# A change to a kernel

A Trainium2 kernel in raw Bass. Each change is traced through the code before it is run; then its result is given, and at the end why.

## The inputs

From the reference program:

~~~python
kernel_name = 'mk_audio_tower_d4_tok_audfeat512_r4_7ce488'
~~~

The reference program's inputs, by name, type and shape:

~~~text
x: float32 [4, 750, 128]
L0_tok_weight: float32 [128, 384]
L0_tok_bias: float32 [128]
L0_attn_expand: float32 [128, 544]
L0_attn_project: float32 [256, 128]
L0_attn_position_bias_mult: float32 []
L0_ffn_gfc1_w: float32 [128, 128]
L0_ffn_gfc1_b: float32 [128]
L0_ffn_gfc2_w: float32 [8, 128]
L0_ffn_gfc2_b: float32 [8]
L0_ffn_W1: float32 [512, 128]
L0_ffn_b1: float32 [512]
L0_ffn_W2: float32 [128, 512]
L0_ffn_b2: float32 [128]
L0_ffn_ln_g: float32 [128]
L0_ffn_ln_b: float32 [128]
L0_ffn_tv_W1: float32 [8, 512, 128]
L0_ffn_tv_b1: float32 [8, 512]
L0_ffn_tv_W2: float32 [8, 128, 512]
L0_ffn_tv_b2: float32 [8, 128]
L0_ffn_tv_ln_g: float32 [8, 128]
L0_ffn_tv_ln_b: float32 [8, 128]
L1_attn_Wq: float32 [128, 128]
L1_attn_bq: float32 [128]
L1_attn_Wk: float32 [128, 128]
L1_attn_bk: float32 [128]
L1_attn_Wv: float32 [128, 128]
L1_attn_bv: float32 [128]
L1_attn_Wo: float32 [128, 128]
L1_attn_bo: float32 [128]
L1_ffn_gate_Wk: float32 [128, 128]
L1_ffn_gate_bk: float32 [128]
L1_ffn_expert_queries: float32 [8, 128]
L1_ffn_Wqkv: float32 [8, 384, 128]
L1_ffn_bqkv: float32 [8, 384]
L1_ffn_Wo: float32 [8, 128, 128]
L1_ffn_bo: float32 [8, 128]
L1_ffn_g1: float32 [8, 128]
L1_ffn_be1: float32 [8, 128]
L1_ffn_W1: float32 [8, 512, 128]
L1_ffn_bf1: float32 [8, 512]
L1_ffn_W2: float32 [8, 128, 512]
L1_ffn_bf2: float32 [8, 128]
L1_ffn_g2: float32 [8, 128]
L1_ffn_be2: float32 [8, 128]
L2_attn_Wq: float32 [128, 128]
L2_attn_Wk: float32 [128, 128]
L2_attn_Wv: float32 [128, 128]
L2_attn_W1: float32 [16, 256]
L2_attn_b1: float32 [16]
L2_attn_W2: float32 [1, 16]
L2_attn_b2: float32 [1]
L2_ffn_attn_w: float32 [128, 1]
L2_ffn_attn_b: float32 [1]
L2_ffn_gate_w: float32 [128, 8]
L2_ffn_gate_b: float32 [8]
L2_ffn_w1: float32 [8, 128, 512]
L2_ffn_b1: float32 [8, 512]
L2_ffn_w2: float32 [8, 512, 128]
L2_ffn_b2: float32 [8, 128]
L3_attn_Wq: float32 [1024, 128]
L3_attn_Wk: float32 [1024, 128]
L3_attn_Wv: float32 [1024, 128]
L3_attn_Wo: float32 [128, 1024]
L3_ffn_gate_w: float32 [128, 8]
L3_ffn_gate_b: float32 [8]
L3_ffn_w1: float32 [8, 128, 256]
L3_ffn_b1: float32 [8, 256]
L3_ffn_w2: float32 [8, 256, 128]
L3_ffn_b2: float32 [8, 128]
~~~

## The kernel

This version passes the check below. Parts that the changes do not touch are left out, as marked.

~~~python
from contextlib import ExitStack, contextmanager
import concourse.bass as bass
from concourse import mybir
F32 = mybir.dt.float32
BF16 = mybir.dt.bfloat16
ALU = mybir.AluOpType
ACT = mybir.ActivationFunctionType
X = mybir.AxisListType.X
XY = mybir.AxisListType.XY
B, T_IN, D = 4, 750, 128
CONTEXT = 3
T = T_IN - CONTEXT + 1
P = 128
NT = (T + P - 1) // P
TP = NT * P
H0 = 3 * P
HALVES = ((0, H0), (H0, T))
E = 8
QK0 = 16
HD = D // E
F = 512
FT = F // P
F3 = 256
WINDOW = 128
PAD = WINDOW // 2
# ... lines 26 to 29 left out
W1_Q, W1_K, W1_V, W1_O, W1_BIAS, W1_END = 0, 128, 256, 384, 1536, 1545
WQ_BIAS, WQ_END = 384, 386
WR_O, WR_UP, WR_DOWN, WR_BIAS, WR_NORM, WR_END = 0, 128, 640, 1154, 1159, 1161
# ... lines 33 to 52 left out
    at, out = 0, {}
# ... lines 54 to 57 left out
CONST_AT, CONST_END = offsets(CONST)
# ... lines 59 to 78 left out
class Tally:
    def __init__(self, engine, per_turn):
        self.engine, self.per_turn, self.n, self.loops = engine, per_turn, {}, []
    def now(self, name):
        value = self.n.get(name, 0)
        for register, loop in self.loops:
            per = self.per_turn.get((self.engine, loop, name), 0)
            if per:
                value = register * per + value
        return value
    def take(self, name, count=1):
        self.n[name] = self.n.get(name, 0) + count
        return self.now(name)
    @contextmanager
    def loop(self, eng, name, turns, entered):
        before = dict(self.n)
        eng.sem_inc(entered, 1)
        with eng.Fori(0, turns) as i:
# ... lines 97 to 99 left out
        for key, n in list(self.n.items()):
            per = n - before.get(key, 0)
            self.per_turn[(self.engine, name, key)] = per
            self.n[key] = before.get(key, 0) + turns * per
def key_tiles(n):
    return list(range((n + P - 1) // P))
class Attention:
    def __init__(self, units, keys, scale, mask=None, product_mask=None, additive=False):
        self.units, self.keys, self.scale, self.mask = units, keys, scale, mask
        self.product_mask, self.additive = product_mask, additive
def causal_keys(tile):
    return min((tile + 1) * P, T)
LAYER0 = Attention(NT, lambda u: causal_keys(u % NT), 0.25, "rel")
LAYER1 = Attention(NT, lambda u: 2 * P, float(D) ** -0.5, product_mask="band")
LAYER2 = Attention(NT, lambda u: T, 1.0, additive=True)
LAYER3 = Attention(NT, lambda u: causal_keys(u % NT), float(D) ** -0.5, product_mask="diagonal")
Q_PARTS, K_PARTS = (0, 0, 1, 0, 1, 2), (0, 1, 0, 2, 1, 0)
STACK = len(Q_PARTS) * HD
SHIFT = 2
# ... lines 119 to 130 stand in the diff
        for i in range(HALF):
            yield "peak", 0, 0, i
            if i == 9:
                yield from [("keys", 1, i) for i in range(4)]
        for i in range(LEAD):
            yield "peak", 0, 1, i
            if i == 1:
                yield "shift", 0, 0
        return
    now, before, after, keys = e < E, e > 0, e + 1 < E, e + 2 < E
    peaks = [("peak", e, 1, i) for i in range(LEAD, HALF)] if now else []
    if after:
        peaks += [("peak", e + 1, 0, i) for i in range(HALF)] + [("peak", e + 1, 1, i) for i in range(LEAD)]
    peaks = iter(peaks)
    def ahead():
        for step in peaks:
            yield step
            return
# ... lines 149 to 195 stand in the diff
            if step[0] == "ahead":
                yield from ahead()
# ... lines 198 to 205 stand in the diff
    return ap if n <= 512 else ap.rearrange("p (a n) -> p a n", a=2)
def audio_tower(nc, A, per_turn):
    with ExitStack() as ctx:
        def sb(name, shape, dt=F32):
            return ctx.enter_context(nc.sbuf_tensor(name, shape, dt))
        S = {name: ctx.enter_context(nc.semaphore(name)) for name in SEMAPHORES}
        ps = ctx.enter_context(nc.psum_tensor("ps", [P, 8, 512], F32))
        const = sb("const", [P, CONST_END])
        rows = sb("rows", [P, ROWS_END])
# ... lines 215 to 221 stand in the diff
        h = sb("h", [P, NT, D])
        xn = sb("xn", [P, NT, D])
        x1 = sb("x1", [P, NT, D])
        y = sb("y", [P, NT, D])
        att = sb("att", [P, NT, D])
        xnT = sb("xnT", [P, TPAD])
        attT = sb("attT", [P, TP])
        QT = sb("QT", [P, 2, TP])
        KT = sb("KT", [P, 2, TP])
        V = sb("V", [P, NT + 1, D])
        hid = sb("hid", [P, FT, TP])
        masked = sb("masked", [P, 2, TP])
        probs = sb("probs", [P, 2, TP])
        probsT = sb("probsT", [P, 6, P])
        merged = sb("merged", [P, 2 * F])
        merged_b1 = sb("merged_b1", [P, FT])
# ... lines 238 to 252 left out
        parts = sb("parts", [P, 2, 3, TP], BF16)
        q_stack0 = sb("q_stack", [P, E, TP], BF16)
        k_stack0 = sb("k_stack", [STACK + SHIFT, E, TP], BF16)
        maskb = sb("maskb", [P, 3 * P], BF16)
        identb = sb("identb", [P, P], BF16)
        V32_0 = sb("V32", [P, NT, E, PLACE])
# ... lines 259 to 276 left out
        STACK_COLS, V_COLS = E * TP // 2, NT * E * PLACE
# ... lines 278 to 280 left out
        shift_rows = shared[:, 2 * STACK_COLS + V_COLS:2 * STACK_COLS + V_COLS + TP // 2].bitcast(BF16)
        q_stack, k_stack, V32 = (q_stack0, q_stack1), (k_stack0, k_stack1), (V32_0, V32_1)
# ... lines 283 to 289 left out
        xT_ = xnT[:, PAD:PAD + TP]
        onerow = const[0:1, CONST_AT["ones"][0]:CONST_AT["ones"][0] + P]
        def row(ap):
            return ap[0:1]
        def tile_of(ap, t):
            return ap[:, t * P:(t + 1) * P]
        def flat(ap):
            return ap[:, :, :].rearrange("p t d -> p (t d)")
        def wrow_of(r):
            return wrow[:, r * P:(r + 1) * P]
# ... lines 300 to 307 stand in the diff
            return min(P, T - j * P)
        def tanh_ring(i):
            return hid[:, i % 4, :] if i % 4 < 2 else masked[:, i % 4 - 2, :]
        def mask_ap(spec, u):
            n = spec.keys(u)
            at = CONST_AT[spec.mask][0] + (NT - 1 - u % NT) * P
            return cut(const[:, at:at + n], n)
        block = ctx.enter_context(nc.Block())
        @block.sync
        def _(sp):
            n = Tally("sync", per_turn)
            sp.dma_start(const[:, :], A["const"]).then_inc(S["consts_loaded"], 16)
            sp.dma_start(rows[:, :], A["rows"].broadcast_to([P, ROWS_END])).then_inc(S["consts_loaded"], 16)
            sp.dma_start(flat(hid)[:, 0:2 * E * P], A["merge_rows"].broadcast_to([P, 2 * E * P]))\
                .then_inc(S["consts_loaded"], 16)
            sp.sem_inc(S["h_free"], 1)
            def load(src, at, k):
                sp.wait_ge(S["wts_free"], n.take("wts_free"))
                sp.dma_start(wts[:, k, 0:src.shape[2]], src[at, :, :]).then_inc(S[f"wts_loaded{k}"], 16)
# ... lines 327 to 335 stand in the diff
                for part in range(3):
                    sp.wait_ge(S["parts_ready"], n.take("parts_ready"))
                    for i, (stack, order) in enumerate(((q_stack, Q_PARTS), (k_stack, K_PARTS))):
                        for g in range(len(order)):
                            if order[g] == part:
                                sp.dma_start(stack[x % 2][g * HD:(g + 1) * HD, :, 0:T], parts[:, i, part, 0:T])\
                                    .then_inc(S["stacks_loaded"], 16)
            def experts():
                for e in range(-1, E + 1):
                    if 1 <= e < E - 1:
                        stacks(e + 1)
                    for what, *at in expert_steps(e):
                        n.take("ring_done", ENTRIES.get(what, 0))
                        if what == "values" and at[1] == 1:
                            if e < 0:
                                stacks(0)
                            if at[0] + 1 < E:
                                sp.wait_ge(S["ring_done"], n.now("ring_done"))
                                load_wq(at[0] + 1)
                        elif what == "shift":
                            x, g = at
                            sp.wait_ge(S["ring_done"], n.now("ring_done"))
                            sp.dma_start(q_stack[x % 2][STACK:STACK + SHIFT, GROUP * g:GROUP * (g + 1), 0:T],
                                         shift_rows[0:SHIFT * GROUP, 0:T]).then_inc(S["shift_loaded"], 16)
                            if e < 0:
                                stacks(1)
                        elif what == "merge" and at[1] == 0 and e < E:
                            sp.wait_ge(S["wr_free"], n.take("wr_free"))
                            load_wr(e)
                n.take("wr_free")
            with n.loop(sp, "batch", B, S["loop_entered"]) as b:
                sp.wait_ge(S["x_free"], n.take("x_free"))
                sp.dma_start(xT[:, 0:T_IN], A["xT"][b, :, :]).then_inc(S["x_loaded"], 16)
                sp.dma_start(tv[:, :, :], A["tv"]).then_inc(S["tasks_loaded"], 16)
# ... lines 370 to 376 left out
                sp.wait_ge(S["h_final"], n.take("h_final"))
# ... lines 378 to 380 left out
                sp.dma_start(A["out"][b, full:T, :], h[0:T - full, NT - 1, :]).then_inc(S["h_stored"], 16)
                sp.wait_ge(S["h_stored"], n.take("h_stored", 32))
                sp.sem_inc(S["h_free"], 1)
        @block.gpsimd
        def _(pool):
# ... lines 386 to 394 left out
            def split():
                pool.wait_ge(S["rounded_ready"], n.take("rounded_ready"))
                pool.sem_inc(S["parts_ready"], 1)
                both = ((0, QT[:, 0, 0:T]), (1, KT[:, 0, 0:T]))
# ... lines 399 to 407 left out
            def affine(buf, scale, bias, done):
                pool.tensor_tensor(buf[:, :, :], buf[:, :, :], over(wrow_of(scale)), ALU.mult)
                pool.drain()
                pool.tensor_tensor(buf[:, :, :], buf[:, :, :], over(wrow_of(bias)), ALU.add)
                pool.drain().then_inc(S[done], 1)
            def experts():
                pool.memset(lift[:, T:TP], 0.0)
                pool.memset(V32_1[:, :, :, HD:PLACE], 0.0)
                pool.drain()
                pool.memset(V32_1[:, :, :, HD:HD + 1], 1.0)
                pool.drain()
                pool.memset(k_stack1[STACK:STACK + SHIFT, :, :], -1.0)
                pool.drain().then_inc(S["shared_ready"], 1)
                split()
# ... lines 422 to 428 stand in the diff
                        pool.wait_ge(S["ring_done"], n.now("ring_done"))
                        split()
                    for what, *at in expert_steps(e):
                        n.take("ring_done", ENTRIES.get(what, 0))
                        if what in ("norm1", "norm2") and at[1] == 2:
                            power(1)
                        elif what == "turn_x1":
                            pool.wait_ge(S["ring_done"], n.now("ring_done"))
                            affine(x1, R_G1, R_BE1, "x1_affine")
                        elif what == "norm2" and at[1] == 4:
# ... lines 439 to 446 left out
        def _(pe):
            n = Tally("tensor", per_turn)
            def turn(src, waited=False):
                if not waited:
                    pe.wait_ge(S["operand_ready"], n.take("operand_ready"))
                for half in range(2):
                    for t in range(3):
                        mm = pe.transpose(ps[:, 4 + half, t * P:(t + 1) * P], src[:, 3 * half + t, :], ident)
                    mm.then_inc(S[f"turned{half}"], 1)
                for half in range(2):
                    pe.wait_ge(S[f"copied{half}"], n.take(f"copied{half}"))
            def feat(blocks, rhs, wait=True):
                base = n.now("feat_done")
                i = 0
                for w in blocks:
                    m = w.shape[1]
                    for lo, hi in HALVES:
# ... lines 464 to 469 left out
                if wait:
                    pe.wait_ge(S["feat_done"], n.now("feat_done"))
            def stream(jobs, start, first=0):
                base = n.now("feat_done") - first
                for i, (reads, terms, (lo, hi)) in enumerate(jobs, first):
                    pe.wait_ge(S["feat_done"], base + (max(reads, i - 3) if reads else i - 3))
                    for c, (w, rhs) in enumerate(terms):
                        mm = pe.matmul(ps[:, (start + i) % 4, 0:hi - lo], w, rhs[:, lo:hi],
                                       start=(c == 0), stop=(c == len(terms) - 1))
                    mm.then_inc(S["feat_ready"], 1)
# ... lines 480 to 485 left out
            def back(src, reads, bank=4):
                pe.wait_ge(S["feat_done"], reads)
                for half in range(2):
                    for t in range(3):
                        mm = pe.transpose(ps[:, bank + half, t * P:(t + 1) * P], tile_of(src, 3 * half + t), ident)
                    mm.then_inc(S["tok_ready"], 1)
            def tok(tiles, products, done, width=D):
                base = n.now(done)
                for t in range(tiles):
# ... lines 495 to 497 left out
                    for i, (lhs, rhs) in enumerate(terms):
                        mm = pe.matmul(ps[:, 4 + t % 4, 0:width], lhs, rhs, start=(i == 0), stop=(i == len(terms) - 1))
                    mm.then_inc(S["tok_ready"], 1)
                pe.wait_ge(S[done], n.take(done, tiles))
            def attention(spec, query, key, value, dv, between=None, ahead=None):
                def scores(u):
                    keys = spec.keys(u)
# ... lines 505 to 507 left out
                    for a in parts:
                        mm = pe.matmul(ps[:, 2 * (u % 2) + a, 0:width], query(u), key(u)[:, a * width:(a + 1) * width],
                                       start=True, stop=not (spec.additive or masked_by is not None),
                                       skip_group_check=True)
                    if masked_by is not None:
                        left = min(masked_by.shape[1], keys - u * P if spec.product_mask == "diagonal" else keys)
                        for a in parts:
                            lo, hi = max(a * width, keys - left), (a + 1) * width
                            if lo < hi:
                                at = lo - (keys - left)
                                mm = pe.matmul(ps[:, 2 * (u % 2) + a, lo - a * width:width], identb[:, :],
# ... lines 519 to 531 left out
                    else:
                        mm.then_inc(S["scores_ready"], 1)
                def spread_out(u):
                    pe.wait_ge(S["probs_ready"], n.take("probs_ready"))
                    tiles = key_tiles(spec.keys(u))
                    for half in range(2):
                        for j in tiles[3 * half:3 * half + 3]:
                            mm = pe.transpose(ps[:, 4 + half, (j % 3) * P:(j % 3 + 1) * P],
                                              probs[:, u % 2, j * P:(j + 1) * P], ident)
                        if tiles[3 * half:]:
                            mm.then_inc(S[f"turned{half}"], 1)
                def weigh(u):
                    tiles = key_tiles(spec.keys(u))
                    for j in tiles:
                        if j % 3 == 0:
                            pe.wait_ge(S[f"copied{j // 3}"], n.take(f"copied{j // 3}"))
                        mm = pe.matmul(ps[:, 6 + u % 2, 0:dv], probsT[:, j, :], value(u, j),
                                       start=(j == 0), stop=(j == len(tiles) - 1))
                    mm.then_inc(S["heads_ready"], 1)
                scores(0)
                scores(1)
                if between:
                    between()
                for u in range(spec.units):
                    spread_out(u)
                    if u + 2 < spec.units:
                        scores(u + 2)
                    elif u + 1 == spec.units and ahead:
                        ahead()
                    weigh(u)
# ... lines 562 to 573 stand in the diff
                    n.take("peak_done")
                    turns["pair"] += 1
                    first = 2 + 2 * ((turns["pair"] - 1) % 2)
                    return ps[:, first:first + 2, :]
                def transposes(out, tiles):
                    for i, src in enumerate(tiles):
# ... lines 580 to 594 stand in the diff
                        pe.wait_ge(S["stacks_loaded"], n.take("stacks_loaded", 2 * len(Q_PARTS) * 16))
                    out, m = pair(), keys_in(j)
                    for a in range(2):
                        mm = pe.matmul(out[0:m, a, 0:T // 2], q_stack[k][0:STACK, head, j * P:j * P + m],
                                       k_stack[k][0:STACK, head, a * T // 2:(a + 1) * T // 2], start=True, stop=True)
                    mm.then_inc(S["peak_ready"], 1)
                def shift(x, g):
                    pe.wait_ge(S["shift_split"], n.take("shift_split"))
                    for half in range(2):
                        out = bank()
                        for t in range(3):
                            mm = pe.matmul(out[0:SHIFT * GROUP, t * P:(t + 1) * P],
# ... lines 607 to 630 stand in the diff
                    pe.wait_ge(S[ready], n.take(ready))
                    for half in range(2):
                        out = bank()
# ... lines 634 to 640 stand in the diff
                        mm = pe.matmul(out[:, t // 3, (t % 3) * P:(t % 3 + 1) * P], tile_of(attT, t),
                                       wr[:, WR_O:WR_O + P], start=True, stop=True)
                    mm.then_inc(S["peak_ready"], 1)
                def up(i):
                    half, f = divmod(i, FT)
                    lo, hi = HALVES[half]
                    if f == 0:
                        pe.wait_ge(S["ring_done"], made["x1"] - (1 - half))
                    out = bank()
                    pe.matmul(out[:, 0:hi - lo], wr[:, WR_UP + f * P:WR_UP + (f + 1) * P], attT[:, lo:hi],
                              start=True, stop=True).then_inc(S["ring_ready"], 1)
                    made["up", half] = n.now("ring_done")
                def down(half):
                    lo, hi = HALVES[half]
                    pe.wait_ge(S["ring_done"], made["up", half])
                    out = bank()
                    for f in range(FT):
                        mm = pe.matmul(out[:, 0:hi - lo], wr[:, WR_DOWN + f * P:WR_DOWN + (f + 1) * P],
                                       hid[:, f, lo:hi], start=(f == 0), stop=(f == FT - 1))
                    mm.then_inc(S["ring_ready"], 1)
                    made["down"] = n.now("ring_done")
                def back():
                    pe.wait_ge(S["ring_done"], made["down"])
                    out = pair()
                    for half in range(2):
                        mm = transposes(out[:, half, :], [tile_of(down_out, 3 * half + t) for t in range(3)])
# ... lines 667 to 673 stand in the diff
                    pe.matmul(out[:, 0:hi - lo], w, xT_[:, lo:hi], start=True, stop=True).then_inc(S["ring_ready"], 1)
# ... lines 675 to 683 stand in the diff
                    for what, *at in expert_steps(e):
                        if what == "scores":
                            scores(e, *at)
                        elif what == "peak":
                            peak(*at)
                        elif what == "shift":
                            shift(*at)
                        elif what == "weigh":
                            weigh(*at)
                        elif what == "divide":
                            divide(*at)
                        elif what == "turn_att":
                            turned(att, "att_ready", "att")
                        elif what == "out":
                            out_product()
                        elif what == "turn_x1":
                            turned(x1, "x1_ready", "x1")
                        elif what == "up":
                            up(at[1])
                        elif what == "down":
                            down(at[1])
                        elif what == "back":
                            back()
                        elif what == "keys":
# ... lines 708 to 714 stand in the diff
            with n.loop(pe, "batch", B, S["loop_entered"]):
                pe.wait_ge(S["x_loaded"], n.take("x_loaded", 16))
                tw = C("tok_w")
                tok(NT, lambda t: [(onerow, row(R("tok_b")))] +
                    [(xT[:, t * P + i:(t + 1) * P + i], tw[:, i * P:(i + 1) * P]) for i in range(CONTEXT)], "tok_done_v")
                turn(xn)
                feat([C("expand_q"), C("expand_k"), C("expand_lin"), C("expand_pre")], xT_, False)
                tok(NT, lambda t: [(tile_of(xT_, t), C("expand_v"))], "tok_done_a", 2 * P)
                pe.wait_ge(S["feat_done"], n.now("feat_done"))
                pe.wait_ge(S["operand_ready"], n.take("operand_ready"))
                attention(LAYER0, lambda u: QT[0:QK0, 0, u * P:(u + 1) * P], lambda u: KT[0:QK0, 0, :],
                          lambda u, j: V[:, j, :], D)
                turn(att)
                pj = C("project")
                tok(NT, lambda t: [(tile_of(hid[:, 2, :], t), pj[:, 0:P]), (tile_of(attT, t), pj[:, P:2 * P])],
                    "tok_done_v")
                turn(xn)
                feat([C("gfc1")], xT_)
                pe.wait_ge(S["operand_ready"], n.take("operand_ready"))
                pe.matmul(ps[:, 4, 0:8], spread[:, :], C("gfc2"), start=True, stop=True).then_inc(S["tok_ready"], 1)
                pe.wait_ge(S["operand_ready"], n.take("operand_ready"))
                feat([merged[:, f * P:(f + 1) * P] for f in range(FT)], xT_)
                pe.wait_ge(S["operand_ready"], n.take("operand_ready"))
                tok(NT, lambda t: [(tile_of(hid[:, f, :], t), merged[:, F + f * P:F + (f + 1) * P]) for f in range(FT)],
                    "tok_done_v")
                turn(xn)
                feat([C("rope_qa"), C("rope_qb"), C("rope_ka"), C("rope_kb")], xT_, False)
                vrow = row(C("valid"))
                tok(NT + 1, lambda t: [(vrow[:, t * P:(t + 1) * P], row(R("bv1"))), (tile_of(xnT, t), C("v1"))],
                    "tok_done_v")
                pe.wait_ge(S["feat_done"], n.now("feat_done"))
                pe.wait_ge(S["operand_ready"], n.take("operand_ready"))
                attention(LAYER1, lambda u: tile_of(QT[:, 0, :], u), lambda u: keyT[:, u * P:(u + 2) * P],
                          lambda u, j: V[:, u + j, :], D)
# ... lines 749 to 757 left out
                pe.wait_ge(S["feat_done"], n.now("feat_done"))
# ... lines 759 to 766 left out
                pe.matmul(ps[:, 4, 0:8], spread[:, :], C("gate_w2"), start=True, stop=True).then_inc(S["tok_ready"], 1)
# ... lines 768 to 788 left out
                def third_attention(k, first=False, last=False):
# ... lines 790 to 793 left out
                    pe.wait_ge(S["feat_done"], n.now("feat_done"))
# ... lines 795 to 809 left out
                def fourth_back(k, reads):
                    pe.wait_ge(S["tok_done_v"], n.now("tok_done_v"))
                    back((attT[:, :], QT[:, 0, :])[k], reads)
                    n.take("tok_done_v", 2)
                def fourth_turn(k):
                    before = n.now("feat_done")
# ... lines 816 to 823 left out
                pe.wait_ge(S["tok_done_v"], n.now("tok_done_v"))
        @block.scalar
        def _(act):
            n = Tally("scalar", per_turn)
            def turned(dst):
                act.wait_ge(S["turned1"], n.take("turned1"))
                act.activation(dst[:, H0:T], ps[:, 5, 0:T - H0], ACT.Copy).then_inc(S["copied1"], 1)
            def feat(blocks):
                i = 0
                for func, dst, opts in blocks:
                    for half, (lo, hi) in enumerate(HALVES):
                        act.wait_ge(S["feat_ready"], n.take("feat_ready"))
                        more = {"accum_out": half_sum[:, half:half + 1]} if "sums" in opts else {}
                        for out in [dst] + opts.get("also", []):
                            last = act.activation(out[:, lo:hi], ps[0:dst.shape[0], i % 4, 0:hi - lo], func,
                                                  bias=opts.get("bias", 0.0), **more)
                        last.then_inc(S["feat_done"], 1)
                        i += 1
            def stream(start, out, func, bias, plane, final):
                tiles = len(bias) - 1
                jobs = [(half, f) for half in HALVES for f in range(tiles)] + [(half, None) for half in HALVES]
                for i, ((lo, hi), f) in enumerate(jobs):
                    act.wait_ge(S["feat_ready"], n.take("feat_ready"))
                    dst = out if f is None else hid[:, plane + f, :]
                    act.activation(dst[:, lo:hi], ps[:, (start + i) % 4, 0:hi - lo], final if f is None else func,
                                   bias=bias[-1] if f is None else bias[f]).then_inc(S["feat_done"], 1)
            def load_exp():
                act.activation(exp_of_one[:, :], ones[:, 0:1], ACT.Exp)
                act.drain()
            def values(dst):
                for t in range(NT):
                    act.wait_ge(S["tok_ready"], n.take("tok_ready"))
                    act.activation(dst[:, t, :], ps[:, 4 + t % 4, 0:D], ACT.Copy).then_inc(S["tok_done_a"], 1)
            def attention(spec, between=None, ahead=None):
                def tanh_layer(u):
                    for order, g in enumerate(additive_groups()):
# ... lines 860 to 862 left out
                        act.activation(tanh_ring(order)[:, 0:T], hid[:, 2, 0:T], ACT.Tanh,
                                       bias=hqb[:, u * (P // 8) + g:u * (P // 8) + g + 1])\
                            .then_inc(S["hidden_ready"], 1)
                def exponentials(u):
                    act.wait_ge(S["max_ready"], n.take("max_ready"))
                    keys = spec.keys(u)
                    src = masked[:, u % 2, 0:keys] if spec.mask else scores_ap(u, keys)
                    dst = probs[:, u % 2, 0:keys] if spec.mask else cut(probs[:, u % 2, 0:keys], keys)
                    act.activation(dst, src, ACT.Exp, bias=neg_top[:, u % 2:u % 2 + 1],
                                   scale=1.0 if spec.mask else spec.scale,
                                   accum_out=total[:, u % 4:u % 4 + 1]).then_inc(S["probs_ready"], 1)
                def copy_half(u):
                    tiles = len(key_tiles(spec.keys(u)))
                    if tiles > 3:
                        act.wait_ge(S["turned1"], n.take("turned1"))
                        act.activation(flat(probsT[:, 3:tiles, :]), ps[:, 5, 0:(tiles - 3) * P], ACT.Copy)\
                            .then_inc(S["copied1"], 1)
                used = n.now("hidden_used")
# ... lines 881 to 889 left out
                for u in range(spec.units):
# ... lines 891 to 893 left out
                            tanh_layer(u + 2)
                        exponentials(u + 2)
                    elif u + 1 == spec.units and ahead:
                        ahead()
            def gate_exponentials(tiles):
                act.wait_ge(S["logits_ready"], n.take("logits_ready"))
                act.activation(ex[:, 0:tiles, :], lg2[:, 0:tiles, :], ACT.Exp).then_inc(S["exps_ready"], 1)
            def experts():
                turns = {"ring": 0}
# ... lines 903 to 919 stand in the diff
                    n.take("shift_loaded", 16)
                    turns["shift"] = 1
                    for lo, hi in HALVES:
# ... lines 923 to 932 stand in the diff
                    lo, hi = HALVES[i % 2]
                    src = entry()
                    bias = wq[:, WQ_BIAS + i // 2:WQ_BIAS + i // 2 + 1]
                    act.activation(parts[:, i // 2, 0, lo:hi], src[:, 0:hi - lo], ACT.Identity, bias=bias)
                    act.activation((QT, KT)[i // 2][:, 0, lo:hi], src[:, 0:hi - lo], ACT.Identity, bias=bias)\
                        .then_inc(S["ring_done"], 1)
                    if i == 3:
                        act.drain().then_inc(S["rounded_ready"], 1)
                def values(x, half):
                    src = entry()
                    act.activation(V32[x % 2][:, 3 * half:3 * half + 3, :, 0:HD],
                                   src[:, 0:H0].rearrange("p (t h d) -> p t h d", t=3, h=E), ACT.Copy)\
                        .then_inc(S["ring_done"], 1)
                def gelu(dst, half, bias):
                    lo, hi = HALVES[half]
                    src = entry()
                    act.activation(dst[:, lo:hi], src[:, 0:hi - lo], ACT.Gelu, bias=wr[:, bias:bias + 1])\
                        .then_inc(S["ring_done"], 1)
                turns["shift"] = 0
                for e in range(-1, E + 1):
                    for what, *at in expert_steps(e):
                        if what == "scores":
                            scores(*at)
# ... lines 956 to 968 stand in the diff
                        elif what == "up":
                            gelu(hid[:, at[1] % FT, :], at[1] // FT, WR_BIAS + at[1] % FT)
                        elif what == "down":
                            gelu(down_out, at[1], WR_BIAS + FT)
                        elif what == "load_exp" and e < E:
                            load_exp()
                n.take("stacks_loaded", 2 * len(Q_PARTS) * 16)
            def columns(k, at, count):
                return [wts[:, k, at + i:at + i + 1] for i in range(count)]
            act.wait_ge(S["consts_loaded"], 48)
            act.activation(C("rel"), C("rel"), ACT.Sigmoid, bias=R("mult")).then_inc(S["decay_ready"], 1)
            with n.loop(act, "batch", B, S["loop_entered"]):
                n.take("tok_ready", NT)
                turned(xT_)
                feat([(ACT.Copy, QT[0:QK0, 0, :], {}), (ACT.Copy, KT[0:QK0, 0, :], {}),
                      (ACT.Copy, hid[:, 0, :], {}), (ACT.Gelu, hid[:, 1, :], {})])
                for t in range(NT):
                    act.wait_ge(S["tok_ready"], n.take("tok_ready"))
                    act.activation(y[:, t, :], ps[:, 4 + t % 4, P:2 * P], ACT.Gelu)
                    act.activation(V[:, t, :], ps[:, 4 + t % 4, 0:P], ACT.Copy).then_inc(S["tok_done_a"], 1)
                attention(LAYER0)
                turned(attT)
                n.take("tok_ready", NT)
                turned(xT_)
                feat([(ACT.Relu, hid[:, 0, :], {"bias": C("gfc1_b"), "sums": True})])
                n.take("tok_ready")
                feat([(ACT.Relu, hid[:, f, :], {"bias": merged_b1[:, f:f + 1]}) for f in range(FT)])
                n.take("tok_ready", NT)
                turned(xT_)
                rb = C("rope_bias")
                feat([(ACT.Identity, hid[:, i, :], {"bias": rb[:, i:i + 1]}) for i in range(4)])
                n.take("tok_ready", NT + 1)
                attention(LAYER1)
                turned(attT)
# ... lines 1003 to 1059 left out
        def _(v):
# ... lines 1061 to 1088 left out
            def turned(dst):
                v.wait_ge(S["turned0"], n.take("turned0"))
                v.tensor_copy(dst[:, 0:H0], ps[:, 4, 0:H0]).then_inc(S["copied0"], 1)
            def tok(tiles, use, done=True):
                for t in range(tiles):
                    v.wait_ge(S["tok_ready"], n.take("tok_ready"))
                    use(t, ps[:, 4 + t % 4, :]).then_inc(S["tok_done_v"], 1)
            def tok_measured(use, dst):
                for t in range(NT):
                    v.wait_ge(S["tok_ready"], n.take("tok_ready"))
                    use(t, ps[:, 4 + t % 4, :]).then_inc(S["tok_done_v"], 1)
# ... lines 1100 to 1113 left out
            def attention(spec, dst, between=None):
                def peak(u):
                    v.wait_ge(S["scores_ready"], n.take("scores_ready"))
                    keys, i = spec.keys(u), u % 2
# ... lines 1118 to 1133 left out
                def copy_half(u):
                    tiles = min(3, len(key_tiles(spec.keys(u))))
                    v.wait_ge(S["turned0"], n.take("turned0"))
                    v.tensor_copy(flat(probsT[:, 0:tiles, :]), ps[:, 4, 0:tiles * P]).then_inc(S["copied0"], 1)
                def divide(u):
# ... lines 1139 to 1194 left out
            def experts():
                turns = {"pair": 0}
                def entry():
                    v.wait_ge(S["peak_ready"], n.take("peak_ready"))
                    turns["pair"] += 1
                    first = 2 + 2 * ((turns["pair"] - 1) % 2)
                    return ps[:, first:first + 2, :]
                def peak(g, i):
                    head, j = divmod(i, NT)
# ... lines 1204 to 1213 left out
                def divide(g):
# ... lines 1215 to 1230 left out
                def add_product(base):
                    v.wait_ge(S[base], n.take(base))
                    src = entry()
                    halves = [flat(buf).rearrange("p (a n) -> p a n", a=2) for buf in (y, x1)]
                    v.tensor_tensor(halves[0], src[:, :, 0:H0], halves[1], ALU.add).then_inc(S["peak_done"], 1)
                    v.drain()
                def merge(x, i):
# ... lines 1238 to 1300 left out
            with n.loop(v, "batch", B, S["loop_entered"]):
# ... lines 1302 to 1419 left out
                with n.loop(v, "l2", E // 2, S["loop_entered"]) as pair:
                    for k in range(2):
                        gate_column(pair * 2 + k, 1)
                        v.wait_ge(S["feat_done"], n.take("feat_done", 2 * (FT + 1)))
# ... lines 1424 to 1475 left out
def _layout(a):
    import numpy as np
    f32 = np.float32
    def down(w, tiles):
# ... lines 1480 to 1532 left out
    for e in range(E):
        wq, wk, wv = a["L1_ffn_Wqkv"][e].reshape(3, D, D)
        bq, bk, bv = a["L1_ffn_bqkv"][e].reshape(3, D)
# ... lines 1536 to 1571 left out
~~~

## The check

Each version is built for the chip and then run in the instruction-level simulator with its race detector on. The run must end, and the outputs must be finite and agree with the reference within bounds. A version can fail by a data race, a semaphore race, a deadlock, NaN or inf, wrong values, a read of memory that it has not written, or a refusal by the build. The simulator fills memory that was never written with NaN and refuses most reads of bytes that still belong to an earlier tile. The race detector takes semaphore waits and drains, with what follows from them, as order. Queue order serves between TensorE's matmuls and transposes, except in the row-tile case below; on another engine it does not order a compute instruction's write after an earlier compute instruction's read, whatever the distance. It also counts as data races, when nothing orders them, two engines on one PSUM bank and 32-partition quadrant, reads included; two matmuls from different row tiles of one tiling mode into one bank and quadrant; and two Pool instructions in which different Q7 cores both read or both write the same 16 partitions, the cores being counted from each operand's start partition. A wait on an engine's compute instruction covers its earlier compute instructions. Most reads of SBUF or PSUM bytes last written under another tensor's name are refused, padding included.

## Change 1, to the kernel above

~~~diff
--- before.py
+++ after.py
@@ -119,12 +119,21 @@
 SIDE = 4
 PLACE = 32
 GROUP = P // PLACE
-UNITS = E * NT
+UNITS = 2 * E * NT
 HALF = GROUP * NT
+BLOCKS = UNITS // SIDE
 LEAD = 6
+RING = (0, 1, 7)
 def unit(u):
-    group, rest = divmod(u, HALF)
-    return group * GROUP + rest % GROUP, rest // GROUP
+    group, rest = divmod(u, 2 * HALF)
+    half, rest = divmod(rest, HALF)
+    return group * GROUP + rest % GROUP, rest // GROUP, half
+AT = {
+    "weigh": 6, "divide0": 53, "divide1": 5, "turn_att": 17, "out": 21, "norm1": (23, 25, 27, 29, 31),
+    "turn_x1": 35, "ffn": 43, "shift1": 2, "back": 47, "norm2": (49, 51, 53, 55, 57), "merge": (75, 77, 79),
+    "values": (25, 29), "shift0": 85, "keys": (69, 73, 81, 89),
+    "quiet": (12, 22, 26, 30, 50, 54, 58, 62, 74, 78),
+}
 def expert_steps(e):
     if e < 0:
         yield from [("keys", 0, i) for i in range(4)] + [("values", 0, i) for i in range(2)]
@@ -149,47 +158,48 @@
     extra = {}
     def put(u, *steps):
         extra.setdefault(u, []).extend(steps)
-    for b in range(UNITS // SIDE - 1 if now else 0):
-        for half in range(2):
-            put(SIDE * b + SIDE + 1 + half, ("weigh", e, b, half))
+    def weigh(x, b):
+        u = SIDE * b + AT["weigh"]
+        if (u < UNITS) == (x == e):
+            put(u % UNITS, ("weigh", x, b))
+            if b % NT == NT - 1:
+                put(u % UNITS, ("lift", x, b // (2 * NT), b // NT % 2))
+    for x in (e - 1, e):
+        for b in range(BLOCKS if 0 <= x < E else 0):
+            weigh(x, b)
     if now:
-        put(26, ("lift", e, 0))
-        put(28, ("divide", e, 0))
-    quiet = ()
+        put(AT["divide0"], ("divide", e, 0))
     if before:
-        quiet = QUIET
-        put(1, ("weigh", e - 1, UNITS // SIDE - 1, 0))
-        put(2, ("weigh", e - 1, UNITS // SIDE - 1, 1), ("lift", e - 1, 1))
-        put(4, ("divide", e - 1, 1))
-        put(8, ("turn_att", e - 1))
-        put(10, ("out", e - 1))
-        for i in range(5):
-            put(11 + i, ("norm1", e - 1, i))
-        put(17, ("turn_x1", e - 1))
-        for i in range(8):
-            put(21, ("up", e - 1, i), ("ahead",))
-            if i == 2 and now:
-                put(21, ("shift", e, 1))
+        put(AT["divide1"], ("divide", e - 1, 1))
+        put(AT["turn_att"], ("turn_att", e - 1))
+        put(AT["out"], ("out", e - 1))
+        for i, u in enumerate(AT["norm1"]):
+            put(u, ("norm1", e - 1, i))
+        put(AT["turn_x1"], ("turn_x1", e - 1))
+        for i in range(2 * FT):
+            put(AT["ffn"], ("up", e - 1, i), ("ahead",))
+            if i == AT["shift1"] and now:
+                put(AT["ffn"], ("shift", e, 1))
         for i in range(2):
-            put(21, ("down", e - 1, i), ("ahead",))
-        put(21, ("load_exp", e - 1))
-        put(23, ("back", e - 1))
-        for i in range(5):
-            put(24 + i, ("norm2", e - 1, i))
-        for i in range(3):
-            put(37 + i, ("merge", e - 1, i))
+            put(AT["ffn"], ("down", e - 1, i), ("ahead",))
+        put(AT["ffn"], ("load_exp", e - 1))
+        put(AT["back"], ("back", e - 1))
+        for i, u in enumerate(AT["norm2"]):
+            put(u, ("norm2", e - 1, i))
+        for i, u in enumerate(AT["merge"]):
+            put(u, ("merge", e - 1, i))
     elif now:
-        put(19, ("shift", e, 1))
+        put(39, ("shift", e, 1))
     if after:
-        for i in range(2):
-            put(12 + 2 * i, ("values", e + 1, i))
-        put(42 if before else 43, ("shift", e + 1, 0))
+        for i, u in enumerate(AT["values"]):
+            put(u, ("values", e + 1, i))
+        put(AT["shift0"], ("shift", e + 1, 0))
     if keys:
-        for i in range(4):
-            put((34, 36, 40, 44)[i], ("keys", e + 2, i))
+        for i, u in enumerate(AT["keys"]):
+            put(u, ("keys", e + 2, i))
     for u in range(UNITS):
         if now:
-            if u not in quiet:
+            if u % 2 == 0 and not (before and u in AT["quiet"]):
                 yield from ahead()
             yield "scores", u
         for step in extra.get(u, ()):
@@ -198,8 +208,7 @@
             else:
                 yield step
     assert next(peaks, None) is None
-QUIET = (6, 11, 13, 15, 25, 27, 29, 31, 37, 39)
-ENTRIES = {"scores": 2, "shift": 2, "keys": 1, "values": 1, "turn_att": 2, "turn_x1": 2, "up": 1, "down": 1}
+ENTRIES = {"scores": 1, "shift": 2, "keys": 1, "values": 1, "turn_att": 2, "turn_x1": 2, "up": 1, "down": 1}
 def additive_groups():
     return [4 * (i % 4) + i // 4 for i in range(P // 8)]
 def cut(ap, n):
@@ -215,7 +224,7 @@
         shared = sb("shared", [P, E * 2 * F])
         wts = sb("wts", [P, 2, W2_END])
         wq = sb("wq", [P, WQ_END])
-        bvrow = sb("bvrow", [P, P])
+        bv = sb("bv", [P, 1])
         wr = sb("wr", [P, WR_END])
         wrow = sb("wrow", [P, 6 * P])
         xT = sb("xT", [P, TP + CONTEXT - 1])
@@ -300,8 +309,8 @@
         def scores_ap(u, n):
             return ps[:, 2 * (u % 2), 0:n] if n <= 512 else ps[:, 2 * (u % 2):2 * (u % 2) + 2, 0:n // 2]
         def probs_ring(u):
-            return (probs[:, 0, :], probs[:, 1, :], masked[:, 0, :], masked[:, 1, :], flat(probsT),
-                    merged[:, 0:TP], QT[:, 1, :], flat(V))[u % (2 * SIDE)]
+            slot = u % (2 * SIDE)
+            return (probs, masked)[slot // 4][:, slot // 2 % 2, slot % 2 * H0:(slot % 2 + 1) * H0]
         lift = xT[:, 0:TP]
         down_out = KT[:, 1, :]
         def keys_in(j):
@@ -327,9 +336,9 @@
             def load_wq(x):
                 sp.dma_start(wq[:, 0:WQ_BIAS], A["l1"][x, :, 0:W1_O]).then_inc(S["wq_loaded"], 16)
                 sp.dma_start(wq[:, WQ_BIAS:WQ_END], A["l1"][x, :, W1_BIAS:W1_BIAS + 2]).then_inc(S["wq_loaded"], 16)
-                sp.dma_start(bvrow[0:1, :], A["l1_rows"][x:x + 1, 0:P]).then_inc(S["wq_loaded"], 16)
             def load_wr(x):
                 sp.dma_start(wr[:, :], A["l1"][x, :, W1_O:W1_END]).then_inc(S["wr_loaded"], 16)
+                sp.dma_start(bv[:, :], A["l1_rows"][x, 0:P].rearrange("(p o) -> p o", o=1)).then_inc(S["wr_loaded"], 16)
                 sp.dma_start(wrow[:, P:6 * P], A["l1_rows"][x, P:6 * P].partition_broadcast(P))\
                     .then_inc(S["wr_loaded"], 16)
             def stacks(x):
@@ -422,7 +431,7 @@
                 split()
                 for e in range(-1, E + 1):
                     if e > 0:
-                        pool.wait_ge(S["wr_loaded"], n.take("wr_loaded", 32))
+                        pool.wait_ge(S["wr_loaded"], n.take("wr_loaded", 48))
                         pool.tensor_tensor(x1[:, :, :], xn[:, :, :], over(wrow_of(R_BO)), ALU.add)
                         pool.drain().then_inc(S["base_ready"], 1)
                     if 1 <= e < E - 1:
@@ -562,12 +571,13 @@
             def experts():
                 turns = {"ring": 0, "pair": 0}
                 made = {}
+                lift0 = n.now("lifted")
                 def bank():
-                    if turns["ring"] >= 2:
-                        pe.wait_ge(S["ring_done"], n.now("ring_done") - 1)
+                    if turns["ring"] >= 3:
+                        pe.wait_ge(S["ring_done"], n.now("ring_done") - 2)
                     n.take("ring_done")
                     turns["ring"] += 1
-                    return ps[:, (turns["ring"] - 1) % 2, :]
+                    return ps[:, RING[(turns["ring"] - 1) % 3], :]
                 def pair():
                     if turns["pair"] >= 2:
                         pe.wait_ge(S["peak_done"], n.now("peak_done") - 1)
@@ -580,15 +590,14 @@
                         mm = pe.transpose(out[:, i * P:(i + 1) * P], src, ident)
                     return mm
                 def scores(e, u):
-                    head, j = unit(u)
-                    k, m = e % 2, keys_in(j)
-                    if u % HALF == 0:
+                    head, j, half = unit(u)
+                    (lo, hi), k, m = HALVES[half], e % 2, keys_in(j)
+                    if u % (2 * HALF) == 0:
                         pe.wait_ge(S["shift_loaded"], n.take("shift_loaded", 16))
-                    for half, (lo, hi) in enumerate(HALVES):
-                        out = bank()
-                        pe.matmul(out[0:m, 0:hi - lo], k_stack[k][0:STACK + SHIFT, head, j * P:j * P + m],
-                                  q_stack[k][0:STACK + SHIFT, head, lo:hi], start=True, stop=True)\
-                            .then_inc(S["ring_ready"], 1)
+                    out = bank()
+                    pe.matmul(out[0:m, 0:hi - lo], k_stack[k][0:STACK + SHIFT, head, j * P:j * P + m],
+                              q_stack[k][0:STACK + SHIFT, head, lo:hi], start=True, stop=True)\
+                        .then_inc(S["ring_ready"], 1)
                 def peak(x, g, i):
                     head, j, k = GROUP * g + i // NT, i % NT, x % 2
                     if g == 0 and i == 0:
@@ -607,24 +616,24 @@
                                            peaks2[:, g, 3 * half + t, :, :].rearrange("p s h -> p (s h)"),
                                            identb[:, :], start=True, stop=True)
                         mm.then_inc(S["ring_ready"], 1)
-                def weigh(x, b, half):
-                    lo, hi = HALVES[half]
-                    if (x, b) == (E - 1, UNITS // SIDE - 1):
-                        pe.wait_ge(S["ring_done"], n.now("ring_done") - (1 - half))
+                def weigh(x, b):
+                    if (x, b) == (E - 1, BLOCKS - 1):
+                        pe.wait_ge(S["ring_done"], n.now("ring_done"))
                     if b % NT == 0 and (x, b) != (0, 0):
-                        pe.wait_ge(S["lifted"], n.take("lifted"))
+                        pe.wait_ge(S["lifted"], lift0 + (BLOCKS // NT * x + b // NT))
                     for i in range(SIDE):
-                        head, j = unit(SIDE * b + i)
+                        head, j, half = unit(SIDE * b + i)
+                        lo, hi = HALVES[half]
                         m, at = keys_in(j), PLACE * (head % GROUP)
-                        mm = pe.matmul(ps[at:at + PLACE, 6 + half, 0:hi - lo], V32[x % 2][0:m, j, head, :],
-                                       probs_ring(SIDE * b + i)[0:m, lo:hi], start=(j == 0), stop=(j == NT - 1),
+                        mm = pe.matmul(ps[at:at + PLACE, 6, 0:hi - lo], V32[x % 2][0:m, j, head, :],
+                                       probs_ring(SIDE * b + i)[0:m, 0:hi - lo], start=(j == 0), stop=(j == NT - 1),
                                        skip_group_check=True)
                     if b % NT == NT - 1:
                         mm.then_inc(S["group_ready"], 1)
                 def divide(x, g):
                     out = pair()
                     for half in range(2):
-                        pe.wait_ge(S["lifted"], n.now("lifted") + half + 1)
+                        pe.wait_ge(S["lifted"], lift0 + (BLOCKS // NT * x + 2 * g + half + 1))
                         mm = transposes(out[:, half, :], [tile_of(lift, 3 * half + t) for t in range(3)])
                     mm.then_inc(S["peak_ready"], 1)
                 def turned(src, ready, key):
@@ -634,7 +643,7 @@
                         transposes(out, [src[:, 3 * half + t, :] for t in range(3)]).then_inc(S["ring_ready"], 1)
                     made[key] = n.now("ring_done")
                 def out_product():
-                    pe.wait_ge(S["wr_loaded"], n.take("wr_loaded", 32))
+                    pe.wait_ge(S["wr_loaded"], n.take("wr_loaded", 48))
                     pe.wait_ge(S["ring_done"], made["att"])
                     out = pair()
                     for t in range(NT):
@@ -667,7 +676,7 @@
                     mm.then_inc(S["peak_ready"], 1)
                 def keys(x, i):
                     if i == 0:
-                        pe.wait_ge(S["wq_loaded"], n.take("wq_loaded", 48))
+                        pe.wait_ge(S["wq_loaded"], n.take("wq_loaded", 32))
                     lo, hi = HALVES[i % 2]
                     w = wq[:, (W1_Q, W1_K)[i // 2]:(W1_Q, W1_K)[i // 2] + P]
                     out = bank()
@@ -675,9 +684,8 @@
                 def values(x, half):
                     out = bank()
                     for i in range(3):
-                        for a, (lhs, rhs) in enumerate(((onerow, row(bvrow)),
-                                                        (tile_of(xT_, 3 * half + i), wq[:, W1_V:W1_V + P]))):
-                            mm = pe.matmul(out[:, i * P:(i + 1) * P], lhs, rhs, start=(a == 0), stop=(a == 1))
+                        mm = pe.matmul(out[:, i * P:(i + 1) * P], tile_of(xT_, 3 * half + i), wq[:, W1_V:W1_V + P],
+                                       start=True, stop=True)
                     mm.then_inc(S["ring_ready"], 1)
                 pe.wait_ge(S["shared_ready"], n.take("shared_ready"))
                 for e in range(-1, E + 1):
@@ -708,7 +716,7 @@
                             keys(*at)
                         elif what == "values":
                             values(*at)
-                n.take("lifted", 2)
+                n.take("lifted", BLOCKS // NT * E)
                 pe.wait_ge(S["ring_done"], n.now("ring_done"))
                 pe.wait_ge(S["peak_done"], n.now("peak_done"))
             pe.wait_ge(S["setup_done"], 1)
@@ -903,17 +911,17 @@
                 def entry():
                     act.wait_ge(S["ring_ready"], n.take("ring_ready"))
                     turns["ring"] += 1
-                    return ps[:, (turns["ring"] - 1) % 2, :]
+                    return ps[:, RING[(turns["ring"] - 1) % 3], :]
                 def halves(dst, func, **more):
                     for lo, hi in HALVES:
                         src = entry()
                         act.activation(dst[:, lo:hi], src[:, 0:hi - lo], func, **more).then_inc(S["ring_done"], 1)
                 def scores(u):
-                    m = keys_in(unit(u)[1])
-                    for lo, hi in HALVES:
-                        src = entry()
-                        act.activation(probs_ring(u)[0:m, lo:hi], src[0:m, 0:hi - lo], ACT.Exp,
-                                       scale=float(HD) ** -0.5).then_inc(S["ring_done"], 1)
+                    head, j, half = unit(u)
+                    (lo, hi), m = HALVES[half], keys_in(j)
+                    src = entry()
+                    act.activation(probs_ring(u)[0:m, 0:hi - lo], src[0:m, 0:hi - lo], ACT.Exp,
+                                   scale=float(HD) ** -0.5).then_inc(S["ring_done"], 1)
                 def shift():
                     if turns["shift"]:
                         act.wait_ge(S["shift_loaded"], n.now("shift_loaded"))
@@ -923,10 +931,10 @@
                         src = entry()
                         act.activation(shift_rows[0:SHIFT * GROUP, lo:hi], src[0:SHIFT * GROUP, 0:hi - lo], ACT.Copy)\
                             .then_inc(S["ring_done"], 1)
-                def lifts():
-                    for half, (lo, hi) in enumerate(HALVES):
-                        act.wait_ge(S["group_ready"], n.take("group_ready"))
-                        act.activation(lift[:, lo:hi], ps[:, 6 + half, 0:hi - lo], ACT.Copy).then_inc(S["lifted"], 1)
+                def lifts(half):
+                    lo, hi = HALVES[half]
+                    act.wait_ge(S["group_ready"], n.take("group_ready"))
+                    act.activation(lift[:, lo:hi], ps[:, 6, 0:hi - lo], ACT.Copy).then_inc(S["lifted"], 1)
                 def keys(x, i):
                     if i == 0 and x > 0:
                         act.wait_ge(S["stacks_loaded"], n.take("stacks_loaded", 2 * len(Q_PARTS) * 16))
@@ -956,13 +964,13 @@
                         elif what == "shift":
                             shift()
                         elif what == "lift":
-                            lifts()
+                            lifts(at[2])
                         elif what == "keys":
                             keys(*at)
                         elif what == "values":
                             values(*at)
                         elif what == "turn_att":
-                            halves(attT, ACT.Copy)
+                            halves(attT, ACT.Identity, bias=bv[:, 0:1])
                         elif what == "turn_x1":
                             halves(attT, ACT.Identity, scale=wr[:, WR_NORM:WR_NORM + 1],
                                    bias=wr[:, WR_NORM + 1:WR_NORM + 2])
~~~

### Trace

**Step 1, inventory.**
- Constants: `UNITS` 48→96, `BLOCKS`=24, `RING=(0,1,7)`. `unit` now also returns a half, and `AT` holds the positions.
- `expert_steps`: weigh is one step per block, lift is per half, and norm, ffn, merge, keys and values positions move. Ahead is issued at even u only.
- `ENTRIES["scores"]` 2→1.
- Buffers: `bvrow` [P,P] becomes `bv` [P,1]. `probs_ring` becomes eight 384-column slots in `probs` and `masked`.
- Sync: `load_wq` makes two DMAs. `load_wr` makes three, the new one writing `bv` (`wr_loaded` +48 per expert).
- Pool: waits for 48.
- PE: three-bank ring, `lift0`, one-half scores, weigh in bank 6 only, absolute `lifted` waits. `out_product` waits 48, `keys` waits 32, and `values` has no bias row.
- ACT: ring banks, one-half exp, `lifts(half)`. `turn_att` becomes Identity with `bias=bv[:, 0:1]`.

**Step 2, peak budget.** Does `assert next(peaks, None) is None` hold? For e=1..6 there are 18+24+6=48 peaks. Even u gives 48, less 10 quiet, plus 8+2 in ffn, making 48. For e=0 all 48 even u are used. For e=7 there are 18 peaks and more calls than that. `shift(e,1)` at 43 needs 18 peaks: 22 even u up to 42, less quiet 12, 22, 26 and 30, gives 18, plus three ffn aheads. At e=0, u=39, 20 have gone. `shift(e+1,0)` at 85 needs 42: 43-10+10=43. All hold.

**Step 3, ring banks.** With N entries taken, `bank()` waits `ring_done >= N-2` from the fourth on. The previous user of the bank is entry N-3, so it is finished. ACT indexes `RING[(turns["ring"] - 1) % 3]` in the same step order, and `ENTRIES` counts one for scores. Bank 7 collides with neither the pairs (2..5) nor weigh (6). Its first use is keys(0,2), taken without a wait. Printed `tok` calls end with a wait on their done count, and the final experts waits cover all ring readers. The left-out lines between LAYER1 and experts show nothing further.

**Step 4, exp before weigh.** Block b weighs after scores(4b+6). That score's `bank()` leaves at most scores 4b+4 and 4b+5 unfinished, so 4b..4b+3 are done. Block 0: at u=6, units 0..3 are done. Block 12: at u=54, 48..51 are done. Block 23: 98 becomes u=2 of the next expert, where only scores 0 and 1 may be pending. At e=8 no scores remain, and `pe.wait_ge(S["ring_done"], n.now("ring_done"))` for (7,23) serves.

**Step 5, slot reuse.** Unit 4b+8 overwrites the slot of 4b. ACT's exp waits for the `ring_ready` of scores(4b+8), which PE issues after weigh(b). The wait covers those earlier matmuls. Slot 7 is `masked[:,1,384:768]`. The halves are 384 and 364 columns wide, so both fit. 96%8=0 keeps the slots aligned across experts.

**Step 6, bank 6 and lift.** Blocks 5, 11, 17 and 23 increment `group_ready`, and ACT copies at u=26, 50, 74 and next 2. Block 6 of x waits `lift0 + 4x + 1`. Block 0 of x=1 waits 4. The last group starts with block 18 of x=7 and waits 31. `n.take("lifted", 32)` matches 4*8 per batch. Accumulation runs j=0..5 with start at j=0 in each head's own quadrant, so no open group shares a zero region.

Does a lift overwrite columns that divide still reads? divide0 at 53 reads both halves, after waits 4x+1 and 4x+2. The next write of half 0 is at 74, behind the `group_ready` of block 17, which PE issues after divide. divide1 at 5 precedes the lift at 26 likewise.

**Step 7, values and stacks.** values(e+1) at 25 overwrites the V32 copy of e-1, last read by weigh at u=2, and ACT's entry wait follows it. The next `load_wq` follows values half 1 at u=29, before keys at 69. Two DMAs give 32, as waited. The pool split at an iteration's start still waits for all `ring_done`.

**Step 8, arithmetic of the bias move.** The weights of a head divide to one, so adding `bv` after division equals adding it to V. After the transpose, feature d is on partition d, and a [P,1] bias fits. The DMA source `(p o) -> p o` puts element p on partition p. The value is right if `bv` has arrived.

**Step 9, who orders the `bv` load before ACT's read?** The write is in `load_wr`, counted on `wr_loaded`. The read is in ACT's `halves(attT, ACT.Identity, bias=bv[:, 0:1])` at u=17 of iteration e. ACT's printed code has no wait on `wr_loaded`. Its entry waits `ring_ready` from PE's `turned(att, "att_ready", "att")`. PE waits `wr_loaded` only in `out_product`, at u=21, after those transposes. PE's previous `wr_loaded` wait was for the previous expert, 48 lower. For e=2 the load is issued at u=75 of iteration 1, PE has seen only 48, and this data needs 96.

**Step 10, indirect paths.** Pool waits for the full count at iteration start and then increments `base_ready`. Vector takes that in `add_product`, at the "out" step, after divide and after `att_ready`. Pool's split feeds sync through `parts_ready`, then `stacks_loaded`. PE waits on those at peak(e+1,0,0), the nineteenth ahead, past u=42. ACT waits on them at keys, u=69. Both are later than 17. Pool's power and affine steps start at norm1, u=25. Sync issues the DMA without waiting for it. `att_ready` comes from Vector's divide, whose body is left out. Its task (numerator over denominator) touches nothing of `wr`, and the diff adds nothing there. Other ACT reads of `wr` (turn_x1 at 35, gelus at 43) come after `out_product`, which explains why they needed no wait.

**Step 11, the reverse direction.** The next `load_wr` waits `wr_free`, at merge u=75, long after ACT's read has fed `out_product`. Only the arrival is unguarded. In time, the DMA has dozens of units to land, so values would probably be right. The detector, however, goes by waits, and the ordering that a kernel author has for a DMA's landing is its completion semaphore, as the Trainium skill's DMA page states.

**Step 12, weighing.** Schedule, ring, slots, lift counts and arithmetic close. The open fault is the `bv` DMA write against ACT's bias read at turn_att, with no printed chain from `wr_loaded` to it. A data race is the forecast. The doubt lies in Vector's unseen divide lines.

Verdict before the run: it fails with a data race (chance of passing: 23 in 100).

### Result

The version failed with a data race.

~~~text
RaceCondition: Single-core race (core 0)
READ(bv) without proper synchronization with prior op WRITE(bv) that updates wr_loaded to 80, but this READ only waited on wr_loaded >= 48. The prior op is SDMA packets on HWDGE queue of SP (qSPDynamicHW) engines 0,1,2,3,4,5,6,7,8,9,10,11,12,13,14,15 (#57 on engine 0).
Prior Instruction I-180 :  SP DMACopy out=[dt.float32@bv_set:[[1, 128], [1, 1]]] in=[dt.float32@in_l1_rows_set+768:[[1, 128], [1, 1]]] queue=qSPDynamicHW mode=Copy oob_is_err=True cce_op=AluOpType.bypass single_packet=False ant_dge_precooked=True  update:S[wr_loaded]+=16
Current Instruction I-11977 : ACT Activation wait:S[ring_ready]>=R[Activation_tmp_11974] out=[dt.float32@attT_set:[[768, 128], [1, 384]]] in=[dt.float32@ps_set+512:[[4096, 128], [1, 384]], dt.float32@bv_set:[[1, 128], [1, 1]], 1, 0] func=ActivationFunctionType.Identity  update:S[ring_done]++1
~~~

## Trying a fix

Step 9 found it: the WRITE of `bv` raising `wr_loaded` to 80 is the middle load of the second `load_wr` (64, 80, 96), while ACT's `turn_att` READ inherits only 48. Waiting for 96 on PE before the transposes orders ACT through `ring_ready`.

~~~diff
--- before.py
+++ after.py
@@ -644,5 +644,4 @@
                     made[key] = n.now("ring_done")
                 def out_product():
-                    pe.wait_ge(S["wr_loaded"], n.take("wr_loaded", 48))
                     pe.wait_ge(S["ring_done"], made["att"])
                     out = pair()
@@ -702,4 +701,5 @@
                             divide(*at)
                         elif what == "turn_att":
+                            pe.wait_ge(S["wr_loaded"], n.take("wr_loaded", 48))
                             turned(att, "att_ready", "att")
                         elif what == "out":
~~~

The wait moves from u=21 to u=17 on the same engine, so the count of 48 per expert stays and `out_product` remains covered. ACT's `ring_ready` wait then carries the full count. No deadlock is expected: the load is issued at u=75 of the previous iteration, and Pool already waits for it at the iteration start. The main risk is a second fault hidden behind the first, in the reuse of bank 7 or in left-out Vector lines. Chance of passing: 77 in 100.

The patched version passed the check.

The run confirms that the moved wait closes the race; the patched version was not run on a chip. It cures: the full count now stands before the increment that the reader awaits. The transposes, which read nothing that `load_wr` loads, can no longer overlap the load. The forecast's "the load is issued at u=75 of the previous iteration" fails for expert 0: iteration 0 has no merge step, and no printed line issues that load.

## Why change 1 failed

The deciding rule is on the Trainium skill's DMA page: a load is known to have landed only when its full completion count is seen. Before the change `turn_att` was a plain Copy, and TensorE itself read `bvrow`, behind the `wq_loaded` wait in `keys`. On a chip nothing ordered the load before the read either, so a stale bias is possible; the long gap from u=75 makes that unlikely; not run.

The trace in hindsight. Steps 9 and 10 decided it, with the right cause.

Three side statements are false. Step 10: "Pool's power and affine steps start at norm1, u=25"; the printed `power(1)` runs at `at[1] == 2`, which is u=27, still later than 17. Step 1: "Ahead is issued at even u only"; ten more stand at u=43, which is odd, as step 2 counts. Step 4: "only scores 0 and 1 may be pending"; at u=2 scores(2), just issued, may be pending too. Units 92 to 95 are still done, so the closing holds.

Step 10 left Vector's `divide` body open. The message settles that doubt: no hidden chain carried the full count. Step 3 leaned on left-out lines between LAYER1 and `experts`. The patched version passes with the ring, slots, lifts and peak schedule unchanged, which supports the conclusions of steps 2 to 8 in the simulator.

To carry over. When a DMA-loaded operand moves to another engine or an earlier step, follow the semaphore chain from that load's full count to the new first reader. A wait on another engine helps only if it precedes, directly or through further waits, an increment that the reader waits for before its read.
